# A change to a kernel

A Trainium2 kernel in raw Bass. Each change is traced through the code before it is run; then its result is given, and at the end why.

## The inputs

From the reference program:

~~~python
kernel_name = 'mk_adj_ffn_d1_adj_256_9159a9'
~~~

The reference program's inputs, by name, type and shape:

~~~text
x: float32 [8, 2048, 256]
adj: int32 [2048, 2048]
L0_gnn_W: float32 [256, 256]
L0_gnn_a: float32 [512, 1]
L0_ffn_router_w1: float32 [256, 128]
L0_ffn_router_b1: float32 [128]
L0_ffn_router_w2: float32 [128, 6]
L0_ffn_router_b2: float32 [6]
L0_ffn_expert_w1: float32 [6, 256, 256]
L0_ffn_expert_b1: float32 [6, 256]
L0_ffn_expert_w2: float32 [6, 256, 256]
L0_ffn_expert_b2: float32 [6, 256]
L0_ffn_expert_w3: float32 [6, 256, 256]
L0_ffn_expert_b3: float32 [6, 256]
~~~

## The kernel

This version passes the check below. Parts that the changes do not touch are left out, as marked.

~~~python
from contextlib import ExitStack
import numpy as np
import concourse.bass as bass
from concourse import mybir
ALU = mybir.AluOpType
ACT = mybir.ActivationFunctionType
AX = mybir.AxisListType
RMAX = bass.bass_isa.ReduceOp.max
F32 = mybir.dt.float32
F32R = mybir.dt.float32r
BF16 = mybir.dt.bfloat16
U8 = mybir.dt.uint8
I32 = mybir.dt.int32
U32 = mybir.dt.uint32
P = 128
BATCH, NODES, FEAT = 8, 2048, 256
TOKENS = BATCH * NODES
KF = FEAT // P
TILES = TOKENS // P
BT = NODES // P
GT = 2
GROUPS = TILES // GT
BG = BT // GT
GW = GT * P
EXPERTS, LAYERS, RH = 6, 3, 128
TOPK = 2
ROW = FEAT + 4
C_W2, C_DW, C_TOKEN, C_FIRST = range(FEAT, ROW)
CHUNK = 1024
CU = CHUNK // P
HALF = 512
HU = HALF // P
CHUNKS = TOPK * TOKENS // CHUNK + EXPERTS - 1
STRIDE = TOKENS + CHUNK
# ... lines 35 to 42 stand in the diff
SW = 2 * FEAT + 2
def at_least(eng, sem, value):
    if not (isinstance(value, int) and value <= 0):
        eng.wait_ge(sem, value)
def waits_apart(eng, passed, *waits):
    for sem, v in waits:
        at_least(eng, sem, v)
    eng.sem_inc(passed, 1)
def project_stage(nc, t, A):
    with ExitStack() as ctx:
        def sb(name, shape, dt):
            return ctx.enter_context(nc.sbuf_tensor(name, shape, dt))
        def sem(name):
            return ctx.enter_context(nc.semaphore(name))
# ... lines 57 to 63 left out
        xT_hi = sb("xT_hi", [P, 2, KF, GW], F32R)
        xT_lo = sb("xT_lo", [P, 2, KF, GW], F32R)
# ... lines 66 to 72 left out
        xsum = sb("xsum", [P, GROUPS, KF], F32)
# ... lines 74 to 77 left out
        ones = sb("ones_bf", [P, 2], BF16)
# ... lines 79 to 88 left out
        ps_T = ctx.enter_context(nc.psum_tensor("ps_T", [P, 2, KF, GW], F32))
        ps_h = ctx.enter_context(nc.psum_tensor("ps_h", [P, 2, GT, 512], F32))
        ps_deg = ctx.enter_context(nc.psum_tensor("ps_deg", [P, BT, 2], F32))
        ps_misc = ctx.enter_context(nc.psum_tensor("ps_misc", [P, 512], F32))
# ... lines 93 to 131 left out
        def batches(eng, body):
            body(0)
            with eng.Fori(1, BATCH) as b:
                body(b)
        @block.sync
        def _(sp):
# ... lines 138 to 140 left out
            def batch(b):
                for u in range(BG):
# ... lines 143 to 156 left out
        def _(pool):
            pool.memset(t.ident[:, :], 0.0).then_inc(ident_zero, 1)
            pool.memset(ones[:, :], 1.0).then_inc(consts, 1)
# ... lines 160 to 163 left out
            def batch(b):
                for s in range(2):
# ... lines 166 to 169 left out
                    pool.tensor_copy(t.adj[:, k, :], adj_bf[:, s, :]).then_inc(adj_halves, 1)
# ... lines 171 to 174 left out
        def _(pe):
            def transposes(n, s):
                at_least(pe, xlo_ready, n - 1)
                pe.wait_ge(xn_ready, (n + 1) * GT)
                for k in range(KF):
                    for u in range(GT):
                        last = pe.transpose(ps_T[:, s, k, u * P:(u + 1) * P], xn[:, s, u, k * P:(k + 1) * P],
                                            t.ident[:, :])
                last.then_inc(transposed, 1)
            def project(n, s):
                at_least(pe, scores_copied, n - 1)
                pe.wait_ge(xlo_ready, n + 1)
                for u in range(GT):
                    for i, (l, r) in enumerate([(xT_hi, w_hi), (xT_hi, w_lo), (xT_lo, w_hi)]):
                        for k in range(KF):
                            last = pe.matmul(ps_h[:, s, u, 0:FEAT + 2], l[:, s, k, u * P:(u + 1) * P], r[:, k, :],
                                             start=(i == 0 and k == 0), stop=(i == 2 and k == KF - 1))
                last.then_inc(h_ready, 1)
            def count(b, s):
                k = b * 2 + s
                pe.wait_ge(adj_halves, 2 * k + 1)
                for i in range(BT):
                    last = pe.matmul(ps_deg[:, i, :], adj_bf[:, s, i * P:(i + 1) * P], ones[:, :],
                                     start=(isinstance(b, int) and s == 0 and i == 0), stop=True,
                                     skip_group_check=True)
                last.then_inc(deg_counted, 1)
# ... lines 201 to 214 left out
            for k in range(KF):
                last = pe.matmul(ps_misc[0:BATCH, 0:FEAT], bsum[:, k, :], w[:, k, 0:FEAT],
                                 start=(k == 0), stop=(k == KF - 1))
            last.then_inc(hsum_ready, 1)
# ... lines 219 to 222 left out
        def _(act):
            act.wait_ge(consts, 2)
            def rows(n, s):
                act.wait_ge(meanvar_ready, (n + 1) * GT)
                act.activation(std[:, s, :], meanvar[:, s, :, 1], ACT.Sqrt, bias=eps[:, 0:1]).then_inc(std_ready, 1)
            def split(n, s):
                act.wait_ge(transposed, n + 1)
                at_least(act, h_ready, n - 1)
                for k in range(KF):
                    last = act.activation(xT_hi[:, s, k, :], ps_T[:, s, k, :], ACT.Copy,
                                          accum_out=xsum[:, n, k:k + 1])
                last.then_inc(xhi_ready, 1)
            def save(n, s, n2):
                act.wait_ge(h_ready, n + 1)
                at_least(act, h_saved[s], n2 * 16)
                act.activation(hsb[:, s, :, :], ps_h[:, s, :, 0:FEAT], ACT.Copy).then_inc(h_copied, 1)
# ... lines 239 to 251 left out
            split(GROUPS - 1, 1)
            save(GROUPS - 2, 0, GROUPS // 2 - 1)
            save(GROUPS - 1, 1, GROUPS // 2 - 1)
            act.wait_ge(exp_in, 1)
            act.activation(t.col_neg[:, :], rel[:, :], ACT.Exp, scale=SLOPE).then_inc(exps_ready, 1)
            act.activation(t.col_pos[:, :], relc[:, :], ACT.Exp).then_inc(exps_ready, 1)
            act.wait_ge(exp_in, 2)
            act.activation(t.row_pos[:, :], qc[:, :], ACT.Exp).then_inc(exps_ready, 1)
            act.activation(t.row_neg[:, :], qs[:, :], ACT.Exp).then_inc(exps_ready, 1)
            for s in range(2):
                act.wait_ge(h_saved[s], GROUPS // 2 * 16)
        @block.vector
        def _(dve):
            dve.wait_ge(weights_in, 32)
            for s in range(2):
                for k in range(KF):
                    last = dve.tensor_tensor_reduce(junk[:, s, k, :], w[:, k, 0:FEAT], arow[:, s, :], 1.0, 0.0, ALU.mult,
                                                    ALU.add, w[:, k, FEAT + s:FEAT + s + 1])
                    last.then_inc(wa_ready, 1)
# ... lines 271 to 273 left out
            dve.tensor_tensor(w_lo[:, :, :], w[:, :, :], w_hi[:, :, :].bitcast(F32), ALU.subtract).then_inc(wlo_ready, 1)
            def moments(n, s, n2):
                dve.wait_ge(x_in[s], (n2 + 1) * 16)
                for u in range(GT):
                    dve.bn_stats(stats[:, s, u, :], xin[:, s, u, :]).then_inc(stats_ready, 1)
                waits_apart(dve, stats_passed, (stats_ready, (n + 1) * GT))
                for u in range(GT):
                    dve.bn_aggr(meanvar[:, s, u, :], stats[:, s, u, :]).then_inc(meanvar_ready, 1)
            def normalise(n, s):
                dve.wait_ge(std_ready, n + 1)
                dve.reciprocal(rstd[:, s, :], std[:, s, :]).then_inc(rstd_ready, 1)
                dve.wait_ge(rstd_ready, n + 1)
                at_least(dve, transposed, n - 1)
                for u in range(GT):
                    dve.tensor_scalar(xn[:, s, u, :], xin[:, s, u, :], meanvar[:, s, u, 0:1], rstd[:, s, u:u + 1],
                                      ALU.subtract, ALU.mult).then_inc(xn_ready, 1)
            def split(n, s):
                dve.wait_ge(xhi_ready, n + 1)
                at_least(dve, h_ready, n - 1)
                dve.tensor_tensor(xT_lo[:, s, :, :], ps_T[:, s, :, :], xT_hi[:, s, :, :].bitcast(F32), ALU.subtract
                                  ).then_inc(xlo_ready, 1)
            def batch(b):
                for u in range(BG):
                    n = b * BG + u
                    moments(n, u % 2, b * (BG // 2) + u // 2)
                    if u or not isinstance(b, int):
                        normalise(n - 1, (u + 1) % 2)
                    if u > 1 or not isinstance(b, int):
                        split(n - 2, u % 2)
            batches(dve, batch)
            normalise(GROUPS - 1, 1)
            split(GROUPS - 2, 0)
            split(GROUPS - 1, 1)
            dve.wait_ge(xhi_ready, GROUPS)
            dve.tensor_reduce(bsum[:, :, :], xsum[:, :, :].rearrange("p (b g) k -> p k b g", b=BATCH), AX.X, ALU.add
                              ).then_inc(bsum_ready, 1)
            dve.wait_ge(scores_copied, GROUPS)
            s2 = score[:, :, 1]
            dve.tensor_reduce(mx[:, :], s2.rearrange("p (b t) -> p b t", b=BATCH), AX.X, ALU.max).then_inc(max_part, 1)
            dve.tensor_copy(s1[:, :], score[:, :, 0]).then_inc(s1_ready, 1)
            dve.tensor_scalar(t.neg_s2[:, :], s2, -1.0, None, ALU.mult).then_inc(tail, 1)
            dve.wait_ge(deg_counted, BT)
            dve.tensor_scalar(t.alone[:, :], ps_deg[:, :, 0], 0.0, None, ALU.is_equal).then_inc(tail, 1)
            dve.wait_ge(hsum_ready, 1)
            dve.tensor_scalar(hmean[:, :], ps_misc[0:BATCH, 0:FEAT], 1.0 / NODES, None, ALU.mult).then_inc(hmean_ready, 1)
# ... lines 319 to 322 left out
            peak = mb[:, :].unsqueeze(2).to_broadcast([P, BATCH, BT])
            dve.wait_ge(max_ready, 1)
            dve.tensor_tensor(of_batch(rel), s2.rearrange("p (b t) -> p b t", b=BATCH), peak, ALU.subtract).then_inc(tail, 1)
            dve.tensor_tensor(of_batch(q), score[:, :, 0].rearrange("p (b t) -> p b t", b=BATCH), peak, ALU.add).then_inc(tail, 1)
            dve.wait_ge(tail, 4)
            dve.tensor_scalar(relc[:, :], rel[:, :], CENTER, None, ALU.add).then_inc(exp_in, 1)
            dve.tensor_scalar(qs[:, :], q[:, :], SLOPE, None, ALU.mult).then_inc(tail, 1)
            dve.tensor_scalar(qc[:, :], q[:, :], -CENTER, None, ALU.add).then_inc(tail, 1)
# ... lines 331 to 333 left out
            dve.tensor_tensor(qs[:, :], qs[:, :], top[:, :], ALU.subtract).then_inc(tail, 1)
            dve.wait_ge(tail, 8)
            dve.tensor_tensor(qc[:, :], qc[:, :], top[:, :], ALU.subtract).then_inc(exp_in, 1)
            dve.wait_ge(exps_ready, 2)
            for i, col in enumerate((t.col_pos, t.col_neg)):
                dve.tensor_copy(t.col_parts[:, :, i, 0], col[:, :]).then_inc(tail, 1)
            dve.wait_ge(tail, 10)
            for i, col in enumerate((t.col_pos, t.col_neg)):
                dve.tensor_tensor(t.col_parts[:, :, i, 1], col[:, :], t.col_parts[:, :, i, 0].bitcast(F32),
                                  ALU.subtract).then_inc(tail, 1)
def attend_stage(nc, t, A):
    with ExitStack() as ctx:
        def sb(name, shape, dt):
            return ctx.enter_context(nc.sbuf_tensor(name, shape, dt))
        def sem(name):
            return ctx.enter_context(nc.semaphore(name))
# ... lines 350 to 357 stand in the diff
        xres = sb("xres", [P, 2, GT, FEAT], F32)
        att = sb("att", [P, GT, FEAT + 2], F32)
        expo = sb("expo", [P, GT, FEAT], F32)
        xrow = sb("xrow", [P, 2, GT, ROW], F32)
        xT = sb("xT_router", [P, KF, GW], F32)
        rh = sb("rh", [P, GW], F32)
        wr1 = sb("wr1", [P, KF, RH], F32)
        wr2 = sb("wr2", [P, EXPERTS], F32)
        br1 = sb("br1", [P, 1], F32)
        br2 = sb("br2", [P, EXPERTS], F32)
        eps = sb("eps2", [P, 1], F32)
        tri = sb("tri", [P, P], BF16)
        ones = sb("ones2", [P, P], BF16)
# ... lines 371 to 373 left out
        rden = sb("rden", [P, GT], F32)
# ... lines 375 to 378 left out
        logits = sb("logits", [P, GT, 8], F32)
        best = sb("best", [P, GT, 8], F32)
        bidx = sb("bidx", [P, GT, 8], U32)
        exin = sb("exin", [P, GT, EXPERTS + 1], F32)
        exout = sb("exout", [P, GT, EXPERTS + 1], F32)
# ... lines 384 to 390 stand in the diff
        posf = sb("posf", [P, GT, TOPK], F32)
        pos = sb("pos", [P, 2, GT, TOPK], I32)
        u_pos = [psum(f"u_pos{i}", [P, 512]) for i in range(GT)]
        u_neg = [psum(f"u_neg{i}", [P, 512]) for i in range(GT)]
        ps_xT = psum("ps_xT", [P, KF, GW])
        ps_rh = psum("ps_rh", [P, 512])
        ps_lg = psum("ps_lg", [P, 512])
        ps_rk = psum("ps_rk", [P, 512])
        lg = ps_lg[:, 0:GT * 8].rearrange("p (u e) -> p u e", u=GT)
        rk = ps_rk[:, 0:2 * GT * EXPERTS].rearrange("p (s u e) -> p s u e", s=2, u=GT)
# ... lines 401 to 403 left out
        s1_in = [sem(f"s1_in{i}") for i in range(2)]
# ... lines 405 to 408 left out
        parts_ready = sem("parts_ready")
        lo_ready = sem("lo_ready")
        mp_ready = sem("mp_ready")
        pos_passed = sem("pos_passed")
        adj_ready = sem("adj_ready")
        mm_ready = sem("mm_ready")
        masks_used = sem("masks_used")
        u_ready = sem("u_ready")
        v_ready = sem("v_ready")
        att_ready = sem("att_ready")
        den_ready = sem("den_ready")
        den1_ready = sem("den1_ready")
# ... lines 421 to 427 stand in the diff
        x1_saved = [sem(f"x1_saved{i}") for i in range(2)]
        stats_ready = sem("stats2_ready")
        stats_passed = sem("stats2_passed")
        meanvar_ready = sem("meanvar2_ready")
        std_ready = sem("std2_ready")
        rstd_ready = sem("rstd2_ready")
        xn_ready = sem("xn2_ready")
        xT_ready = sem("xT_ready")
        xT_copied = sem("xT_copied")
        rh_ready = sem("rh_ready")
        rh_copied = sem("rh_copied")
# ... lines 439 to 443 left out
        edif_in = sem("edif_in")
        edif_ready = sem("edif_ready")
        sel_ready = sem("sel_ready")
        rank_ready = sem("rank_ready")
        pos_ready = sem("pos_ready")
        scattered = [sem(f"scattered{i}") for i in range(2)]
# ... lines 450 to 460 stand in the diff
            for n in range(4):
                body(n, n % 2, True)
# ... lines 463 to 469 stand in the diff
                body(n, n % 2, False)
        def runs(n, lag=0):
            return not isinstance(n, int) or lag <= n < GROUPS + lag
        def half(n, s):
            return (n - s) // 2 if isinstance(n, int) else (n - s) // 2
        @block.sync
        def _(sp):
            sp.dma_start(wr1[:, :, :], A["router_w1"].rearrange("(k p) f -> p k f", p=P)).then_inc(small_in, 16)
            sp.dma_start(wr2[:, :], A["router_w2"]).then_inc(small_in, 16)
            sp.dma_start(br1[:, :], A["router_b1"].rearrange("(p one) -> p one", one=1)).then_inc(small_in, 16)
            sp.dma_start(br2[:, :], A["router_b2"].rearrange("(one e) -> one e", one=1).to_broadcast([P, EXPERTS])
                         ).then_inc(small_in, 16)
            def load_h(m):
# ... lines 483 to 489 stand in the diff
                    at_least(sp, mp_ready, (n - 1) * BT)
                    sp.dma_start(s1row[:, s, :], A["s1_rows"][n].to_broadcast([P, GW])).then_inc(s1_in[s], 16)
                    if not isinstance(n, int) or n >= 2:
# ... lines 493 to 499 stand in the diff
                    sp.dma_start(A["x1"][m], xres[:, s, :, :]).then_inc(x1_saved[s], 16)
                if runs(n):
                    if not isinstance(n, int) or n >= 2:
                        sp.wait_ge(x1_saved[s], half(n, s) * 16)
                        sp.wait_ge(xn_ready, (n - 1) * GT)
                    sp.dma_start(xres[:, s, :, :], A["x"][n]).then_inc(xr_in[s], 16)
            pipeline(sp, body)
            for s in range(2):
                sp.wait_ge(x1_saved[s], GROUPS // 2 * 16)
# ... lines 509 to 515 left out
        def _(pool):
            pool.memset(eps[:, :], EPS).then_inc(const_zero, 1)
            pool.memset(ones[:, :], 1.0).then_inc(const_zero, 1)
# ... lines 519 to 523 left out
            pool.iota(xrow[:, 1, :, C_TOKEN], [[P, GT]], base=-GW, channel_multiplier=1,
                      allow_small_or_imprecise_dtypes=True).then_inc(const_zero, 1)
            pool.wait_ge(const_zero, 6)
            pool.affine_select(out=tri[:, :], in_=ones[:, :], compare_op=ALU.is_gt, fill=0.0, base=0,
# ... lines 528 to 537 stand in the diff
                    m = n - 3
                    o = 1 - s
                    waits_apart(pool, pos_passed, (pos_ready, m + 1))
                    for u in range(GT):
                        for k in range(TOPK):
                            pool.indirect_dma_start(
                                A["lists"], bass.IndirectOffsetOnAxis(ap=pos[:, o, u, k:k + 1].bitcast(U32), axis=0),
                                xrow[:, o, u, :], None, bounds_check=LIST_ROWS - 1).then_inc(scattered[o], 16)
            pipeline(pool, body)
            for s in range(2):
                pool.wait_ge(scattered[s], GROUPS // 2 * 16 * GT * TOPK)
# ... lines 549 to 565 stand in the diff
                                             stop=(j == BT - 1), skip_group_check=True)
                    if u == 1:
                        last.then_inc(masks_used, 1)
# ... lines 569 to 577 stand in the diff
                    at_least(pe, xT_copied, m)
                    for k in range(KF):
                        for u in range(GT):
# ... lines 581 to 611 stand in the diff
        @block.scalar
        def _(act):
            act.wait_ge(const_zero, 6)
# ... lines 615 to 622 stand in the diff
                        act.activation(scaled[:, slot, i, 0:FEAT], hin[:, u, :], ACT.Copy,
# ... lines 624 to 678 stand in the diff
            def scale(m):
                dve.wait_ge(hi_ready, (m + 1) * 2 * GT)
                for u in range(GT):
                    slot = (m * GT + u) % SLOTS
                    for i, col in enumerate((t.col_pos, t.col_neg)):
                        dve.scalar_tensor_tensor(scaled[:, slot, i, FEAT + 2:SW], hin[:, u, :],
# ... lines 685 to 707 stand in the diff
                dve.wait_ge(hm_in[s], (half(m, s) + 1) * 16)
                for u in range(GT):
                    dve.scalar_tensor_tensor(att[:, u, 0:FEAT], hmean[:, s, :], t.alone[:, bass.ds(tile + u, 1)],
# ... lines 711 to 730 stand in the diff
                    dve.bn_stats(stats[:, u, :], xres[:, s, u, :]).then_inc(stats_ready, 1)
# ... lines 732 to 740 stand in the diff
                    dve.tensor_scalar(xrow[:, s, u, 0:FEAT], xres[:, s, u, :], meanvar[:, u, 0:1], rstd[:, u:u + 1],
                                      ALU.subtract, ALU.mult).then_inc(xn_ready, 1)
            def step(m, k, ins):
# ... lines 744 to 837 stand in the diff
            dve.memset(hin[:, :, :], 0.0).then_inc(zero_ready, 1)
            dve.wait_ge(route, GROUPS * STEPS)
            dve.tensor_copy(t.ends[:, :], rank[:, 1, 1, 1, :]).then_inc(counts_ready, 1)
def pad_stage(nc, t):
    with ExitStack() as ctx:
# ... lines 843 to 846 left out
        def _(pool):
            pool.memset(t.pad[:, :, :], 0.0).then_inc(pad_zero, 1)
            pool.wait_ge(pad_zero, 1)
            pool.iota(t.pad[:, :, C_TOKEN], [[1, CU]], base=TOKENS, channel_multiplier=CU,
                      allow_small_or_imprecise_dtypes=True).then_inc(pad_ready, 1)
            pool.wait_ge(pad_ready, 1)
def expert_stage(nc, t, A):
    with ExitStack() as ctx:
        def sb(name, shape, dt):
            return ctx.enter_context(nc.sbuf_tensor(name, shape, dt))
        def sem(name):
            return ctx.enter_context(nc.semaphore(name))
        def psum(name, shape):
            return ctx.enter_context(nc.psum_tensor(name, shape, F32))
        M = FEAT // P
# ... lines 862 to 866 left out
        bias = sb("bias", [P, 2, 2, M], F32)
# ... lines 868 to 887 left out
        before = sb("before", [P, CHUNKS], F32)
# ... lines 889 to 926 left out
        def turns(eng, body):
            body(0, 0)
            body(1, 1)
            with eng.Fori(1, CHUNKS // 2) as i:
                body(i * 2, 0)
                body(i * 2 + 1, 1)
            for c in range(CHUNKS // 2 * 2, CHUNKS):
                body(c, c % 2)
        def half(c, s):
            return (c - s) // 2
# ... lines 937 to 981 left out
        def _(pe):
            def turn_x(c, s, h):
                at_least(pe, xlo_ready, c * 2 + h)
                if h == 0:
                    pe.wait_ge(rows_in[s], (half(c, s) + 1) * 16)
                for k in range(KF):
                    for u in range(HU):
                        last = pe.transpose(ps_x[k][:, u * P:(u + 1) * P],
                                            rows[:, s, h * HU + u, k * P:(k + 1) * P], t.ident[:, :])
                last.then_inc(x_turned, 1)
            def product(out, pairs):
                n = len(pairs)
                for i, (l, r) in enumerate(pairs):
                    last = pe.matmul(out, l, r, start=(i == 0), stop=(i == n - 1))
# ... lines 996 to 1031 left out
        def _(act):
            act.wait_ge(biases_in, 48)
            def turn(c, s):
                for h in range(2):
                    act.wait_ge(x_turned, c * 2 + h + 1)
                    at_least(act, out_ready, (c - 1) * CU + (h + 1) * HU)
                    for k in range(KF):
                        act.activation(act_hi[h][:, k, :], ps_x[k][:, :], ACT.Copy).then_inc(xhi_ready, 1)
# ... lines 1040 to 1057 left out
        def _(dve):
# ... lines 1059 to 1085 left out
            for n in range(EXPERTS * LAYERS):
# ... lines 1087 to 1090 left out
                dve.tensor_tensor(all_lo[:, e, l, :, :], raw[n % 2][:, :, :], all_hi[:, e, l, :, :].bitcast(F32),
                                  ALU.subtract).then_inc(wlo_ready, 1)
# ... lines 1093 to 1095 left out
            def turn(c, s):
                e = dve.value_load(owner_i[0:1, bass.ds(c, 1)], min_val=0, max_val=EXPERTS - 1)
                at_least(dve, out_ready, (c - 1) * CU)
                dve.tensor_copy(cur_hi[:, s, :, :, :], all_hi[:, bass.ds(e, 1), :, :, :].squeeze(1).bitcast(F32)).then_inc(cur_ready, 1)
                dve.tensor_copy(cur_lo[:, s, :, :, :], all_lo[:, bass.ds(e, 1), :, :, :].squeeze(1).bitcast(F32)).then_inc(cur_ready, 1)
                at_least(dve, relu_ready, (c - 1) * ZC)
                dve.tensor_copy(bias[:, s, :, :], bias_all[:, :, bass.ds(e, 1), :].squeeze(2)).then_inc(bias_ready, 1)
                for h in range(2):
                    for k in range(KF):
                        dve.wait_ge(xhi_ready, (c * 2 + h) * KF + k + 1)
                        last = dve.tensor_tensor(act_lo[h][:, k, :], ps_x[k][:, :], act_hi[h][:, k, :].bitcast(F32),
                                                 ALU.subtract)
                    last.then_inc(xlo_ready, 1)
# ... lines 1109 to 1137 left out
        def sb(name, shape, dt):
            return ctx.enter_context(nc.sbuf_tensor(name, shape, dt))
# ... lines 1140 to 1197 left out
~~~

## The check

Each version is built for the chip and then run in the instruction-level simulator with its race detector on. The run must end, and the outputs must be finite and agree with the reference within bounds. A version can fail by a data race, a semaphore race, a deadlock, NaN or inf, wrong values, a read of memory that it has not written, or a refusal by the build. The simulator fills memory that was never written with NaN and refuses most reads of bytes that still belong to an earlier tile.

## Change 1, to the kernel above

~~~diff
--- before.py
+++ after.py
@@ -35,8 +35,10 @@
 IDLE = EXPERTS * STRIDE
 LIST_ROWS = IDLE + CHUNK
 OUT_ROWS = TOKENS + CHUNK
-SLOTS = 2 * BT
-RING = 8
+CH = 4
+NC = BT // CH
+SLOTS = 2 * BT - CH
+AHEAD = BG - 1
 CENTER = 60.0
 SLOPE = 0.2
 EPS = 1e-5
@@ -350,8 +352,8 @@
         def psum(name, shape):
             return ctx.enter_context(nc.psum_tensor(name, shape, F32))
         scaled = sb("scaled", [P, SLOTS, 2, SW], F32R)
-        mask_pos = sb("mask_pos", [P, RING, GW], F32R)
-        mask_neg = sb("mask_neg", [P, RING, GW], F32R)
+        mask_pos = sb("mask_pos", [P, BT, GW], F32R)
+        mask_neg = sb("mask_neg", [P, BT, GW], F32R)
         s1row = sb("s1row", [P, 2, GW], F32)
         hmean = sb("hmean_all", [P, 2, FEAT], F32)
         hin = sb("hin", [P, GT, FEAT], F32)
@@ -384,7 +386,7 @@
         idxf = sb("idxf", [P, GT, TOPK], F32)
         chosen = sb("chosen", [P, GT, TOPK, EXPERTS], F32)
         sel = sb("sel", [P, GT, EXPERTS], BF16)
-        psumw = sb("psumw", [P, 4, GT], F32)
+        prob = sb("prob", [P, 4, GT], F32)
         edif = sb("edif", [P, GT], F32)
         rank = sb("rank", [P, 2, GT, 2, EXPERTS], F32)
         place = sb("place", [P, GT, TOPK, EXPERTS], F32)
@@ -421,7 +423,6 @@
         rden_ready = sem("rden_ready")
         mean_added = sem("mean_added")
         expo_ready = sem("expo_ready")
-        elu_neg = sem("elu_neg")
         elu_pos = sem("elu_pos")
         elu_ready = sem("elu_ready")
         x1_ready = sem("x1_ready")
@@ -450,11 +451,8 @@
         counts_ready = sem("counts_ready")
         zero_ready = sem("zero_ready")
         zero_saved = sem("zero_saved")
-        CH = 4
-        NC = BT // CH
-        PAIR = 2
         (R_LOGITS, R_BEST0, R_BEST1, R_IDX0, R_IDX1, R_DIF, R_IDXF, R_CHOSEN, R_SUM, R_RSUM, R_ONE, R_W1, R_W2,
-         R_DW, R_TOK, R_FIRST, R_RANK0, R_RANK1, R_PLACE, R_POSF) = range(1, 21)
+         R_RANK0, R_DW, R_RANK1, R_TOK, R_FIRST, R_PLACE, R_POSF) = range(1, 21)
         STEPS = 20
         block = ctx.enter_context(nc.Block())
         def pipeline(eng, body, start=0):
@@ -463,7 +461,9 @@
             with eng.Fori(2, (GROUPS - BG) // 2) as i:
                 for s in range(2):
                     body(i * 2 + s, s, True)
-            with eng.Fori((GROUPS - BG) // 2, GROUPS // 2) as i:
+            body(GROUPS - BG, 0, True)
+            body(GROUPS - BG + 1, 1, False)
+            with eng.Fori((GROUPS - BG) // 2 + 1, GROUPS // 2) as i:
                 for s in range(2):
                     body(i * 2 + s, s, False)
             for n in range(GROUPS, GROUPS + 3):
@@ -483,7 +483,7 @@
                 at_least(sp, lo_ready, m * 2 * GT)
                 sp.dma_start(hin[:, :, :], A["h"][m]).then_inc(h_in, 16)
             load_h(0)
-            with sp.Fori(1, BG) as m:
+            with sp.Fori(1, AHEAD) as m:
                 load_h(m)
             def body(n, s, ahead):
                 if runs(n):
@@ -493,7 +493,7 @@
                         sp.wait_ge(mean_added, (n - 1) * GT)
                     sp.dma_start(hmean[:, s, :], A["hmean_rows"][n // BG].to_broadcast([P, FEAT])).then_inc(hm_in[s], 16)
                     if ahead:
-                        load_h(n + BG)
+                        load_h(n + AHEAD)
                 if runs(n, 2):
                     m = n - 2
                     sp.wait_ge(x1_ready, m + 1)
@@ -528,10 +528,10 @@
                                pattern=[[1, P]], channel_multiplier=-1).then_inc(const_ready, 1)
             def body(n, s, ahead):
                 if runs(n):
-                    for j in range(0, BT, PAIR):
-                        r = slice(j % RING, j % RING + PAIR)
-                        pool.wait_ge(adj_ready, n * NC + j // CH + 1)
-                        pool.wait_ge(mp_ready, n * BT + j + PAIR)
+                    for c in range(NC):
+                        r = slice(c * CH, (c + 1) * CH)
+                        pool.wait_ge(adj_ready, n * NC + c + 1)
+                        pool.wait_ge(mp_ready, n * BT + (c + 1) * CH)
                         pool.tensor_tensor(mask_neg[:, r, :], mask_neg[:, r, :].bitcast(F32),
                                            mask_pos[:, r, :].bitcast(F32), ALU.subtract).then_inc(mm_ready, 1)
                 if runs(n, 3):
@@ -549,17 +549,18 @@
         @block.tensor
         def _(pe):
             def attend(n, c):
+                pe.wait_ge(mm_ready, n * NC + c + 1)
+                if c == 0:
+                    pe.wait_ge(lo_ready, (n // BG * BG + AHEAD) * 2 * GT)
+                if c == NC - 1:
+                    pe.wait_ge(lo_ready, (n // BG + 1) * BG * 2 * GT)
                 for u in range(GT):
-                    if u == 0:
-                        pe.wait_ge(mm_ready, (n * BT + (c + 1) * CH) // PAIR)
-                        if c == 0:
-                            pe.wait_ge(lo_ready, (n // BG + 1) * BG * 2 * GT)
                     if c == 0:
                         at_least(pe, att_ready, (n - 1) * GT + u + 1)
                     for j in range(c * CH, (c + 1) * CH):
-                        slot = (n // BG % 2) * BT + j
+                        slot = (n // BG * BT + c * CH) % SLOTS + j % CH
                         for i, (mask, acc) in enumerate(((mask_pos, u_pos[u]), (mask_neg, u_neg[u]))):
-                            st = mask[:, j % RING, u * P:(u + 1) * P]
+                            st = mask[:, j, u * P:(u + 1) * P]
                             pe.matmul(acc[:, 0:FEAT + 2], st, scaled[:, slot, i, 0:FEAT + 2], start=(j == 0), stop=False,
                                       skip_group_check=True)
                             last = pe.matmul(acc[:, 0:FEAT], st, scaled[:, slot, i, FEAT + 2:SW], start=False,
@@ -569,9 +570,6 @@
                     if u == 0 and c == NC - 1:
                         last.then_inc(u_ready, 1)
             def body(n, s, ahead):
-                if runs(n):
-                    attend(n, 0)
-                    attend(n, 1)
                 if runs(n, 2):
                     m = n - 2
                     pe.wait_ge(xn_ready, (m + 1) * GT)
@@ -581,31 +579,32 @@
                             last = pe.transpose(ps_xT[:, k, u * P:(u + 1) * P], xrow[:, s, u, k * P:(k + 1) * P],
                                                 t.ident[:, :])
                     last.then_inc(xT_ready, 1)
+                if runs(n, 3):
+                    pe.wait_ge(sel_ready, n - 3 + 1)
+                    for i, w in enumerate((tri, ones)):
+                        last = pe.matmul(ps_rk[:, i * GT * EXPERTS:(i + 1) * GT * EXPERTS], w[:, :],
+                                         sel[:, :, :], start=(i == 0), stop=True, skip_group_check=True)
+                    last.then_inc(rank_ready, 1)
                 if runs(n):
-                    attend(n, 2)
+                    attend(n, 0)
                 if runs(n, 2):
                     pe.wait_ge(xT_copied, m + 1)
                     at_least(pe, rh_copied, m)
                     for k in range(KF):
                         last = pe.matmul(ps_rh[:, 0:GW], wr1[:, k, :], xT[:, k, :], start=(k == 0), stop=(k == KF - 1))
                     last.then_inc(rh_ready, 1)
-                if runs(n, 3):
-                    m = n - 3
-                    pe.wait_ge(sel_ready, m + 1)
-                    for i, w in enumerate((tri, ones)):
-                        last = pe.matmul(ps_rk[:, i * GT * EXPERTS:(i + 1) * GT * EXPERTS], w[:, :],
-                                         sel[:, :, :], start=(i == 0), stop=True, skip_group_check=True)
-                    last.then_inc(rank_ready, 1)
                 if runs(n):
-                    attend(n, 3)
+                    attend(n, 1)
                 if runs(n, 2):
-                    m = n - 2
                     pe.wait_ge(rh_copied, m + 1)
                     at_least(pe, route, (m - 1) * STEPS + R_LOGITS)
                     for u in range(GT):
                         last = pe.matmul(lg[:, u, 0:EXPERTS], rh[:, u * P:(u + 1) * P], wr2[:, :], start=(u == 0),
                                          stop=True, skip_group_check=True)
                     last.then_inc(logits_ready, 1)
+                if runs(n):
+                    attend(n, 2)
+                    attend(n, 3)
             pe.wait_ge(small_in, 64)
             pe.wait_ge(const_ready, 1)
             pipeline(pe, body)
@@ -615,8 +614,6 @@
             act.wait_ge(small_in, 64)
             def scale(m):
                 act.wait_ge(h_in, (m + 1) * 16)
-                if not isinstance(m, int):
-                    pass
                 for u in range(GT):
                     slot = (m * GT + u) % SLOTS
                     for i, col in enumerate((t.col_pos, t.col_neg)):
@@ -624,55 +621,59 @@
                                        scale=col[:, bass.ds(m * GT + u, 1)]).then_inc(hi_ready, 1)
                 act.activation(scaled[:, bass.ds(m * GT % SLOTS, GT), :, FEAT:FEAT + 2],
                                t.col_parts[:, bass.ds(m * GT, GT), :, :].bitcast(F32), ACT.Copy).then_inc(parts_ready, 1)
-            with act.Fori(0, BG) as m:
+            with act.Fori(0, AHEAD) as m:
                 scale(m)
             def spread(n, c):
-                at_least(act, masks_used, n * NC + c - 1)
-                r = slice(c * CH % RING, c * CH % RING + CH)
-                act.activation(mask_neg[:, r, :], t.adj[:, c * CH:(c + 1) * CH, bass.ds((n % BG) * GW, GW)], ACT.Copy
+                at_least(act, masks_used, (n - 1) * NC + c + 1)
+                act.activation(mask_neg[:, c * CH:(c + 1) * CH, :],
+                               t.adj[:, c * CH:(c + 1) * CH, bass.ds((n % BG) * GW, GW)], ACT.Copy
                                ).then_inc(adj_ready, 1)
             def body(n, s, ahead):
                 if runs(n):
                     spread(n, 0)
-                if runs(n, 1):
-                    m = n - 1
-                    for u in range(GT):
-                        act.wait_ge(u_ready if u == 0 else masks_used, m + 1 if u == 0 else (m + 1) * NC)
-                        if u == 0:
-                            at_least(act, elu_ready, m)
-                        act.activation(att[:, u, :], u_pos[u][:, 0:FEAT + 2], ACT.Copy,
-                                       scale=t.row_pos[:, bass.ds(m * GT + u, 1)]).then_inc(v_ready, 1)
-                if runs(n):
                     spread(n, 1)
                 if runs(n, 3):
                     act.wait_ge(exin_ready, n - 3 + 1)
                     act.activation(exout[:, :, :], exin[:, :, :], ACT.Exp).then_inc(exout_ready, 1)
-                if runs(n) and ahead:
-                    if not isinstance(n, int) or n >= BG:
-                        act.wait_ge(masks_used, (n // BG) * BG * NC)
-                    scale(n + BG)
+                if runs(n):
+                    spread(n, 2)
+                if runs(n, 3):
+                    act.wait_ge(edif_in, n - 3 + 1)
+                    act.activation(edif[:, :], prob[:, 2, :], ACT.Exp).then_inc(edif_ready, 1)
+                if runs(n, 1):
+                    m = n - 1
+                    for u in range(GT):
+                        if u == 0:
+                            act.wait_ge(u_ready, m + 1)
+                            at_least(act, elu_ready, m)
+                        else:
+                            act.wait_ge(masks_used, (m + 1) * NC)
+                        act.activation(att[:, u, :], u_pos[u][:, 0:FEAT + 2], ACT.Copy,
+                                       scale=t.row_pos[:, bass.ds(m * GT + u, 1)]).then_inc(v_ready, 1)
+                if runs(n):
+                    spread(n, 3)
+                if runs(n, 2):
+                    act.wait_ge(xT_ready, n - 2 + 1)
+                    act.activation(xT[:, :, :], ps_xT[:, :, :], ACT.Copy).then_inc(xT_copied, 1)
                 if runs(n, 1):
                     act.wait_ge(rden_ready, m + 1)
                     act.wait_ge(mean_added, (m + 1) * GT)
                     for u in range(GT):
                         act.activation(expo[:, u, :], att[:, u, 0:FEAT], ACT.Exp, scale=rden[:, u:u + 1]
                                        ).then_inc(expo_ready, 1)
-                if runs(n, 3):
-                    act.wait_ge(edif_in, n - 3 + 1)
-                    act.activation(edif[:, :], psumw[:, 2, :], ACT.Exp).then_inc(edif_ready, 1)
-                if runs(n):
-                    spread(n, 2)
+                    act.wait_ge(expo_ready, (m + 1) * GT)
+                    for u in range(GT):
+                        act.activation(att[:, u, 0:FEAT], att[:, u, 0:FEAT], ACT.Relu, scale=rden[:, u:u + 1]
+                                       ).then_inc(elu_pos, 1)
                 if runs(n, 2):
-                    m = n - 2
+                    act.wait_ge(rh_ready, n - 2 + 1)
+                    act.activation(rh[:, :], ps_rh[:, 0:GW], ACT.Relu, bias=br1[:, 0:1]).then_inc(rh_copied, 1)
+                if runs(n) and ahead:
+                    act.wait_ge(masks_used, n * NC + 1)
+                    scale(n + AHEAD)
+                if runs(n, 1):
                     act.wait_ge(meanvar_ready, (m + 1) * GT)
                     act.activation(std[:, :], meanvar[:, :, 1], ACT.Sqrt, bias=eps[:, 0:1]).then_inc(std_ready, 1)
-                    act.wait_ge(xT_ready, m + 1)
-                    act.activation(xT[:, :, :], ps_xT[:, :, :], ACT.Copy).then_inc(xT_copied, 1)
-                if runs(n):
-                    spread(n, 3)
-                if runs(n, 2):
-                    act.wait_ge(rh_ready, m + 1)
-                    act.activation(rh[:, :], ps_rh[:, 0:GW], ACT.Relu, bias=br1[:, 0:1]).then_inc(rh_copied, 1)
             pipeline(act, body)
         @block.vector
         def _(dve):
@@ -685,23 +686,26 @@
                                                  col[:, bass.ds(m * GT + u, 1)],
                                                  scaled[:, slot, i, 0:FEAT].bitcast(F32), ALU.mult, ALU.subtract
                                                  ).then_inc(lo_ready, 1)
-            with dve.Fori(0, BG) as m:
+            with dve.Fori(0, AHEAD) as m:
                 scale(m)
-            def masks(n, s, c):
-                b = n // BG
-                if c == 0:
-                    dve.wait_ge(s1_in[s], (half(n, s) + 1) * 16)
-                at_least(dve, masks_used, n * NC + c - 1)
-                for j in range(c * CH, (c + 1) * CH):
-                    dve.scalar_tensor_tensor(mask_pos[:, j % RING, :], s1row[:, s, :],
-                                             t.neg_s2[:, bass.ds(b * BT + j, 1)],
+            def masks_of(n, s):
+                def mask(j):
+                    if not runs(n):
+                        return
+                    if j == 0:
+                        dve.wait_ge(s1_in[s], (half(n, s) + 1) * 16)
+                    if j % CH == 0:
+                        at_least(dve, masks_used, (n - 1) * NC + j // CH + 1)
+                    dve.scalar_tensor_tensor(mask_pos[:, j, :], s1row[:, s, :],
+                                             t.neg_s2[:, bass.ds(n // BG * BT + j, 1)],
                                              t.adj[:, j, bass.ds((n % BG) * GW, GW)], ALU.is_gt, ALU.mult
                                              ).then_inc(mp_ready, 1)
+                return mask
             def take_out(m, s, u):
                 dve.wait_ge(v_ready, m * GT + u + 1)
                 dve.scalar_tensor_tensor(att[:, u, :], u_neg[u][:, 0:FEAT + 2], t.row_neg[:, bass.ds(m * GT + u, 1)],
                                          att[:, u, :], ALU.mult, ALU.add).then_inc(att_ready, 1)
-            def finish_a(m, s):
+            def finish_a(m, s, mask):
                 tile = (m % BG) * GT
                 dve.wait_ge(att_ready, (m + 1) * GT)
                 dve.tensor_tensor(den[:, :], att[:, :, FEAT], att[:, :, FEAT + 1], ALU.add).then_inc(den_ready, 1)
@@ -711,20 +715,19 @@
                                              att[:, u, 0:FEAT], ALU.mult, ALU.add).then_inc(mean_added, 1)
                 dve.wait_ge(den_ready, m + 1)
                 dve.tensor_tensor(den1[:, :], den[:, :], t.alone[:, bass.ds(tile, GT)], ALU.add).then_inc(den1_ready, 1)
+                mask(12)
                 dve.wait_ge(den1_ready, m + 1)
                 dve.reciprocal(rden[:, :], den1[:, :]).then_inc(rden_ready, 1)
-            def finish_b(m, s):
+            def elu(m):
                 dve.wait_ge(expo_ready, (m + 1) * GT)
-                dve.tensor_scalar(expo[:, :, :], expo[:, :, :], 1.0, -1.0, ALU.min, ALU.add).then_inc(elu_neg, 1)
-                for u in range(GT):
-                    dve.tensor_scalar(att[:, u, 0:FEAT], att[:, u, 0:FEAT], rden[:, u:u + 1], 0.0, ALU.mult, ALU.max
-                                      ).then_inc(elu_pos, 1)
-                dve.wait_ge(elu_neg, m + 1)
                 dve.wait_ge(elu_pos, (m + 1) * GT)
-                dve.tensor_tensor(expo[:, :, :], expo[:, :, :], att[:, :, 0:FEAT], ALU.add).then_inc(elu_ready, 1)
+                dve.scalar_tensor_tensor(expo[:, :, :], expo[:, :, :], 1.0, att[:, :, 0:FEAT], ALU.min, ALU.add
+                                         ).then_inc(elu_ready, 1)
+            def residual(m, s):
                 dve.wait_ge(elu_ready, m + 1)
                 dve.wait_ge(xr_in[s], (half(m, s) + 1) * 16)
-                dve.tensor_tensor(xres[:, s, :, :], xres[:, s, :, :], expo[:, :, :], ALU.add).then_inc(x1_ready, 1)
+                dve.scalar_tensor_tensor(xres[:, s, :, :], expo[:, :, :], -1.0, xres[:, s, :, :], ALU.add, ALU.add
+                                         ).then_inc(x1_ready, 1)
             def moments(m, s):
                 dve.wait_ge(x1_ready, m + 1)
                 for u in range(GT):
@@ -732,9 +735,10 @@
                 waits_apart(dve, stats_passed, (stats_ready, (m + 1) * GT))
                 for u in range(GT):
                     dve.bn_aggr(meanvar[:, u, :], stats[:, u, :]).then_inc(meanvar_ready, 1)
-            def normalise(m, s):
+            def normalise(m, s, mask):
                 dve.wait_ge(std_ready, m + 1)
                 dve.reciprocal(rstd[:, :], std[:, :]).then_inc(rstd_ready, 1)
+                mask(8)
                 dve.wait_ge(rstd_ready, m + 1)
                 at_least(dve, scattered[s], half(m, s) * 16 * GT * TOPK)
                 for u in range(GT):
@@ -744,94 +748,115 @@
                 ins.then_inc(route, 1)
             def need(m, k):
                 dve.wait_ge(route, m * STEPS + k)
-            def choose(m, s):
+            def choose(m, s, mask):
                 dve.wait_ge(logits_ready, m + 1)
                 step(m, R_LOGITS, dve.tensor_tensor(
                     logits[:, :, 0:EXPERTS], lg[:, :, 0:EXPERTS],
                     br2[:, :].unsqueeze(1).to_broadcast([P, GT, EXPERTS]), ALU.add))
+                mask(0)
                 waits_apart(dve, route_passed, (route, m * STEPS + R_LOGITS))
                 for u in range(GT):
                     step(m, R_BEST0 + u, dve.max(best[:, u, :], logits[:, u, :]))
+                mask(1)
                 waits_apart(dve, route_passed, (route, m * STEPS + R_BEST1))
                 for u in range(GT):
                     step(m, R_IDX0 + u, dve.max_index(bidx[:, u, :], best[:, u, :], logits[:, u, :]))
                 step(m, R_DIF, dve.tensor_tensor(exin[:, :, 0:EXPERTS], logits[:, :, 0:EXPERTS],
                                                  best[:, :, 0:1].to_broadcast([P, GT, EXPERTS]), ALU.subtract))
+                mask(2)
                 dve.wait_ge(route, m * STEPS + R_DIF)
                 dve.tensor_tensor(exin[:, :, EXPERTS], best[:, :, 1], best[:, :, 0], ALU.subtract
                                   ).then_inc(exin_ready, 1)
                 step(m, R_IDXF, dve.tensor_copy(idxf[:, :, :], bidx[:, :, 0:TOPK]))
+                mask(3)
                 need(m, R_IDXF)
                 step(m, R_CHOSEN, dve.tensor_tensor(
                     chosen[:, :, :, :], idxf[:, :, :].unsqueeze(3).to_broadcast([P, GT, TOPK, EXPERTS]),
                     iota_e[:, :].unsqueeze(1).unsqueeze(1).to_broadcast([P, GT, TOPK, EXPERTS]), ALU.is_equal))
+                mask(4)
                 need(m, R_CHOSEN)
                 dve.tensor_tensor(sel[:, :, :], chosen[:, :, 0, :], chosen[:, :, 1, :], ALU.add).then_inc(sel_ready, 1)
-            def weigh(m, s):
+                mask(5)
+                mask(6)
+            def weigh(m, s, mask):
                 dve.wait_ge(exout_ready, m + 1)
-                step(m, R_SUM, dve.tensor_reduce(psumw[:, 0, :], exout[:, :, 0:EXPERTS], AX.X, ALU.add))
+                step(m, R_SUM, dve.tensor_reduce(prob[:, 0, :], exout[:, :, 0:EXPERTS], AX.X, ALU.add))
+                mask(7)
                 need(m, R_SUM)
-                step(m, R_RSUM, dve.reciprocal(psumw[:, 1, :], psumw[:, 0, :]))
+                step(m, R_RSUM, dve.reciprocal(prob[:, 1, :], prob[:, 0, :]))
                 need(m, R_RSUM)
-                dve.scalar_tensor_tensor(psumw[:, 2, :], exout[:, :, EXPERTS], -1.0, psumw[:, 1, :], ALU.add, ALU.mult
+                dve.scalar_tensor_tensor(prob[:, 2, :], exout[:, :, EXPERTS], -1.0, prob[:, 1, :], ALU.add, ALU.mult
                                          ).then_inc(edif_in, 1)
-            def place_rows(m, s):
+            def pair_weights(m, s, mask):
                 dve.wait_ge(edif_ready, m + 1)
-                step(m, R_ONE, dve.tensor_scalar(psumw[:, 0, :], edif[:, :], 1.0, None, ALU.add))
+                step(m, R_ONE, dve.tensor_scalar(prob[:, 0, :], edif[:, :], 1.0, None, ALU.add))
+                mask(13)
                 need(m, R_ONE)
-                step(m, R_W1, dve.reciprocal(psumw[:, 3, :], psumw[:, 0, :]))
+                step(m, R_W1, dve.reciprocal(prob[:, 3, :], prob[:, 0, :]))
+                mask(14)
                 need(m, R_W1)
-                step(m, R_W2, dve.tensor_tensor(xrow[:, s, :, C_W2], edif[:, :], psumw[:, 3, :], ALU.mult))
-                need(m, R_W2)
-                step(m, R_DW, dve.tensor_tensor(xrow[:, s, :, C_DW], psumw[:, 3, :], xrow[:, s, :, C_W2], ALU.subtract))
-                step(m, R_TOK, dve.tensor_scalar(xrow[:, s, :, C_TOKEN], xrow[:, 1 - s, :, C_TOKEN], float(GW), None,
-                                                 ALU.add))
-                step(m, R_FIRST, dve.tensor_copy(xrow[:, s, :, C_FIRST], idxf[:, :, 0]))
+                step(m, R_W2, dve.tensor_tensor(xrow[:, s, :, C_W2], edif[:, :], prob[:, 3, :], ALU.mult))
                 dve.wait_ge(rank_ready, m + 1)
                 step(m, R_RANK0, dve.tensor_tensor(
                     rank[:, s, 0, :, :], rk[:, :, 0, :],
                     rank[:, 1 - s, 1, 1, :].unsqueeze(1).to_broadcast([P, 2, EXPERTS]), ALU.add))
+                mask(15)
                 need(m, R_RANK0)
+                step(m, R_DW, dve.tensor_tensor(xrow[:, s, :, C_DW], prob[:, 3, :], xrow[:, s, :, C_W2], ALU.subtract))
                 step(m, R_RANK1, dve.tensor_tensor(
                     rank[:, s, 1, :, :], rk[:, :, 1, :],
                     rank[:, s, 0, 1, :].unsqueeze(1).to_broadcast([P, 2, EXPERTS]), ALU.add))
+                step(m, R_TOK, dve.tensor_scalar(xrow[:, s, :, C_TOKEN], xrow[:, 1 - s, :, C_TOKEN], float(GW), None,
+                                                 ALU.add))
+                step(m, R_FIRST, dve.tensor_copy(xrow[:, s, :, C_FIRST], idxf[:, :, 0]))
                 need(m, R_RANK1)
                 step(m, R_PLACE, dve.tensor_tensor(
                     place[:, :, :, :], chosen[:, :, :, :],
                     rank[:, s, :, 0, :].unsqueeze(2).to_broadcast([P, GT, TOPK, EXPERTS]), ALU.mult))
+            def position(m, s):
                 need(m, R_PLACE)
                 step(m, R_POSF, dve.tensor_reduce(posf[:, :, :], place[:, :, :, :], AX.X, ALU.add))
+            def place_rows(m, s):
                 need(m, R_POSF)
                 dve.tensor_copy(pos[:, s, :, :], posf[:, :, :]).then_inc(pos_ready, 1)
             def body(n, s, ahead):
                 o = 1 - s
-                if runs(n):
-                    masks(n, s, 0)
+                mask = masks_of(n, s)
+                if runs(n, 3):
+                    choose(n - 3, o, mask)
+                    weigh(n - 3, o, mask)
+                else:
+                    for j in range(0, 8):
+                        mask(j)
+                if runs(n, 2):
+                    normalise(n - 2, s, mask)
+                else:
+                    mask(8)
+                for j in range(9, 12):
+                    mask(j)
                 if runs(n, 1):
                     for u in range(GT):
                         take_out(n - 1, o, u)
-                if runs(n):
-                    masks(n, s, 1)
+                    finish_a(n - 1, o, mask)
+                else:
+                    mask(12)
                 if runs(n, 3):
-                    choose(n - 3, o)
+                    pair_weights(n - 3, o, mask)
+                else:
+                    for j in range(13, BT):
+                        mask(j)
                 if runs(n, 1):
-                    finish_a(n - 1, o)
-                if runs(n, 2):
-                    moments(n - 2, s)
+                    elu(n - 1)
                 if runs(n, 3):
-                    weigh(n - 3, o)
-                if runs(n):
-                    masks(n, s, 2)
-                if runs(n, 2):
-                    normalise(n - 2, s)
-                if runs(n) and ahead:
-                    scale(n + BG)
-                if runs(n):
-                    masks(n, s, 3)
+                    position(n - 3, o)
+                if runs(n, 1):
+                    residual(n - 1, o)
                 if runs(n, 3):
                     place_rows(n - 3, o)
+                if runs(n) and ahead:
+                    scale(n + AHEAD)
                 if runs(n, 1):
-                    finish_b(n - 1, o)
+                    moments(n - 1, o)
             dve.wait_ge(small_in, 64)
             dve.wait_ge(const_ready, 1)
             pipeline(dve, body)
~~~

### Trace

1. Hunks in order.
   - Constants: `SLOTS` goes 32 to 28, `RING` is removed, and `CH=4`, `NC=4`, `AHEAD=7` become global.
   - `mask_pos` and `mask_neg` grow from 8 to 16 tiles.
   - `psumw` is renamed `prob`; `elu_neg` is dropped; the route steps are renumbered.
   - `pipeline` peels n=56 (ahead) and n=57 (not ahead).
   - SP: the preload is 7 groups and the running load is `load_h(n + AHEAD)`.
   - Pool subtracts per chunk of 4.
   - PE: new waits in `attend`, new slot formula, reordered body.
   - ACT: `spread` has a whole-group lag, the relu moves here (`elu_pos`), the body is reordered and `scale(n + AHEAD)` comes late.
   - DVE: masks are woven into the chain, the ELU is fused, `moments` moves one body earlier, and `scale` sits near the end.

2. Space. `scaled` was 32·2·514·4 = 131584 bytes and is now 115136, a fall of 16448. The two masks were 8192 bytes each and are now 16384, a rise of 16384. The net is 64 bytes less, and `prob` equals `psumw`. Space is no concern.

3. Pipeline coverage. `ahead` holds for n = 0..3, 4..55 and 56, so `n + AHEAD` runs 7..63. The prologue does 0..6. Every group is scaled once, and bodies 57..63 follow without scaling.

4. Slots. Group m writes slots 2m and 2m+1 mod 28. PE reads `(n // BG * BT + c * CH) % SLOTS + j % CH`. For batch 1 that starts at 16, 20, 24 and 0, and 28 is a multiple of 4, so no chunk wraps inside. Batch 1, j=12 is group 14, slot 28 mod 28 = 0; the two sides agree.

5. Does `scale(n + 7)` overwrite live slots? It replaces group n−7. For n=7 that is group 0, slots 0 and 1, read last by attend(7,0). ACT has `act.wait_ge(masks_used, n * NC + 1)` = 29, which attend(7,0) supplies. For n=8 it replaces group 1, chunk 0 of batch 0, finished long before 33. DVE's lo write follows `hi_ready`, hence the same wait. The overwrite is closed.

6. Who fills the slots before PE reads them? Three parts exist: hi (ACT, `hi_ready`), lo (DVE, `lo_ready`), and columns FEAT:FEAT+2, written by `act.activation(scaled[:, bass.ds(m * GT % SLOTS, GT), :, FEAT:FEAT + 2], ...).then_inc(parts_ready, 1)`, issued after the four hi activations of that group. PE reads `scaled[:, slot, i, 0:FEAT + 2]` and, in the second matmul, `scaled[:, slot, i, FEAT + 2:SW]`, so it reads all three.
   - For c=0, PE waits for `lo_ready` at (8b+7)·4; for c=3, at (8b+8)·4. Both counts are right for lo, and by DVE's `hi_ready` wait also for hi.
   - No printed wait names `parts_ready`. The columns must therefore be ordered some other way.

7. Before the change, the order came through `mm_ready`. All eight scales of batch 0 preceded ACT's first `spread`; for later batches, `scale(n + BG)` for the last group of batch b ran in body 8b−1, before spread(8b,0). ACT's `adj_ready` increment led to Pool's `mm_ready`, then to PE. The Trainium skill's PSUM page describes ScalarE's queue as strict FIFO, with updates attached to engine instructions firing on completion, so that later ACT increment covered the parts write.

8. The same chain now, for n=0. ACT's prologue scales groups 0..6, so their parts precede spread(0,0) and remain covered. Body 0 on ACT is spread(0,0), (0,1), (0,2), (0,3), then `wait masks_used >= 1`, then scale(7): hi×4 (`hi_ready` to 32), then the parts write on slots 14 and 15.
   - PE at attend(0,3) waits `mm_ready >= 4`, from spread(0,3), which is before scale(7).
   - It waits `lo_ready >= 32`, from DVE's scale(7), which waits `hi_ready >= 32`, met by the fourth hi activation and not by the parts activation after it.
   - It then reads slots 12..15, columns 0..257, including group 7's 256 and 257.
   Nothing orders the parts write before this read.

9. Could another PE wait supply the edge? In body 0 PE only attends; `small_in` and `const_ready` precede. In body 8 the PE waits before attend(8,3) are `xn_ready` (from std in ACT body 7), `sel_ready`, `xT_copied`, `rh_copied >= 7` and `att_ready`. ACT issues the `rh` activation before `scale(15)` in body 8, so even that wait leaves scale(15)'s parts out. DVE's four lo instructions give time in practice, but duration is not an order. The gap recurs at each n=8b, and the PE and ACT blocks are printed wholly enough to show it.

10. Deadlock in body 0? attend(0,0) needs the preload, spread and masks; its `masks_used` = 1 releases ACT's scale(7); DVE scale(7) follows its 16 masks; attend(0,3) then gets 32. In body 1, ACT's scale(8) needs 5, from attend(1,0), which needs att_ready 1 and 2 from `take_out` on DVE. ACT reaches scale before `meanvar_ready`, whose `moments` follows DVE's scale. No circle forms.

11. Later bodies. DVE body n runs normalise(n−2) after std from ACT body n−1. PE's transposes wait on it, and `rank_ready` follows `sel_ready` and precedes `pair_weights`. SP saves x1 of n−2 after residual in body n−1. These progress.

12. Masks. `spread` and `mask` wait `(n - 1) * NC + c + 1`, the completion of the previous group's same chunk on PE, which itself followed Pool's read. Mask calls cover 0..15 both with and without the lagged stages. Closed.

13. Values and route. Fused ELU is min(exp,1) + relu, then −1 + x: the same sum. Route order W2, RANK0, DW, RANK1, TOK, FIRST, PLACE, POSF matches the tuple. ACT's in-place relu waits `expo_ready`, DVE waits `elu_pos`, and the next `att` write waits `elu_ready`. Nothing here fails.

14. Weighing. Steps 8 and 9 give one unordered pair, ACT's parts write of group 8b+7 against PE's read in attend(8b,3), met already in group 0. Values would probably come out right on most timings, but a detector that follows semaphore order should report it. A data race is forecast; the remaining doubt is whether the detector credits the timing.

Verdict before the run: it fails with a data race (chance of passing: 11 in 100).

### Result

The version failed with a data race.

~~~text
RaceCondition: Single-core race (core 0)
READ(scaled) without proper synchronization with prior op WRITE(scaled) which is Activation instruction #432, but this READ is only synchronized with Activation instructions through #431.
Prior Instruction I-4758 : ACT Activation out=[dt.float32r@scaled_set+14648:[[28784, 128], [514, 4], [1, 2]]] in=[dt.float32@col_parts_set+56:[[512, 128], [1, 8]], 0, 1, 0] func=ActivationFunctionType.Copy  update:S[parts_ready]++1
Current Instruction I-2264 :  PE Matmult out=[dt.float32@u_pos0_set:[[512, 128], [1, 258]]] in=[dt.float32r@scaled_set+14392:[[28784, 128], [1, 258]], dt.float32r@mask_pos_set+3584:[[4096, 128], [1, 128]]] start_tensor_calc=False stop_tensor_calc=False tile_size=(128, 128) tile_position=(0, 0) 
~~~

## Trying a fix

Steps 6 to 9 already found this fault. The message's WRITE, Activation #432 with `parts_ready`, is group 7's write at slot 14; the PE Matmult reads that slot for mask tile 14, ordered only through #431. The repair must make PE count `parts_ready` before chunk 3.

~~~diff
--- before.py
+++ after.py
@@ -555,4 +555,5 @@
                 if c == NC - 1:
                     pe.wait_ge(lo_ready, (n // BG + 1) * BG * 2 * GT)
+                    pe.wait_ge(parts_ready, (n // BG + 1) * BG)
                 for u in range(GT):
                     if c == 0:
~~~

`scale` raises `parts_ready` once per group, so 8(b+1) counts group 8b+7's write. ACT issues it right after the hi activations that `lo_ready` already needs, and its `masks_used` wait needs only chunk 0 of that body, so no circle forms. Groups through 8b+6 stay covered by `mm_ready`. Later increments come from ACT in order. The remaining risk is a second race in the reordered stages that this first report hid. Chance of passing: 84 in 100.

The patched version passed the check.

The run confirms that the wait orders the parts write before chunk 3; the simulator only, the patched version was not run on a chip. The patch cures the fault. It gives up the overlap of that chunk's start with the parts activation. "The repair must make PE count `parts_ready`" is too strong: issuing the parts activation before the hi activations in ACT's `scale` would let `hi_ready` and `lo_ready` carry the order.

## Why change 1 failed

The deciding rule comes from the message: a read is ordered only after those instructions of another engine that its waits reach, here one activation short. The Trainium skill's architecture page says engines order only by semaphores, so a chip could read columns that are stale or, in batch 0, not yet written. DVE's four lo instructions may hide it; this was not run on a chip. Before the change, every group of a batch was scaled before ACT's spread of that batch's first group, so `adj_ready` and `mm_ready` carried the order.

The trace in hindsight. The forecast was right, and by the reported cause. Step 8 decided it, and step 7 found what protected the earlier kernel. Step 9's list of PE waits leaves out `route`, which DVE raises in `choose` before its `scale(15)`, so it adds no order. The result settles step 14's doubt whether the detector credits timing: it does not. The patched version's pass agrees with steps 5 and 10 to 13 within the simulator. That the gap recurs at n = 8b for later batches follows from the code; the message shows batch 0 only. The cause rested on no left-out line.

To carry over. When a producer's work is moved later in its engine's queue, list every write of each buffer the consumer reads and check that some wait reaches each of them. A wait on a sibling part, here `lo_ready` through `hi_ready`, leaves out an instruction issued after it.
